# A change to a kernel

A Trainium2 kernel in Tile. Each change is traced through the code before it is run; then its result is given, and at the end why.

## The reference

~~~python
import numpy as np
import jax
import jax.numpy as jnp
def _softmax(x, axis=-1):
    return jax.nn.softmax(x, axis=axis)
def _gelu(x):
    return jax.nn.gelu(x, approximate=True)
def _silu(x):
    return jax.nn.silu(x)
def _sigmoid(x):
    return jax.nn.sigmoid(x)
def _layernorm(x, axis=-1, eps=1e-05):
    m = jnp.mean(x, axis=axis, keepdims=True)
    v = jnp.var(x, axis=axis, keepdims=True)
    return (x - m) / jnp.sqrt(v + eps)
def _scatter_add(tgt, idx, src, axis=0):
    return tgt.at[idx].add(src)
def _segment_sum(src, seg, n):
    return jax.ops.segment_sum(src, seg, n)
kernel_name = 'mk_xattn_ffn_d1_seqx_r2_9b4629'
def setup_inputs(seed: int=0):
    np.random.seed(seed)
    _w = jnp.asarray
    def _rec_inputs():
        import jax
        import jax.numpy as jnp
        _rk = jax.random.key(seed)
        x = -0.000125 + 0.9999 * jax.random.normal(jax.random.fold_in(_rk, 1), (8, 1024, 512), jnp.float32)
        _lenS = 1024 - jax.random.randint(jax.random.fold_in(_rk, 7), (8,), 0, max(1, 1024 // 4) + 1, jnp.int32)
        _lenS2 = 64 - jax.random.randint(jax.random.fold_in(_rk, 8), (8,), 0, max(1, 64 // 4) + 1, jnp.int32)
        _ctx_768P = jax.random.normal(jax.random.fold_in(_rk, 11), (8, 16, 384), jnp.float32)
        _ctx_768c = jax.random.dirichlet(jax.random.fold_in(_rk, 511), 0.3 * jnp.ones((16,), jnp.float32), (8, 64))
        _ctx_768t = jnp.einsum('bsk,bkd->bsd', _ctx_768c, _ctx_768P)
        _ctx_768t = _ctx_768t * jax.lax.rsqrt(jnp.mean(jnp.square(_ctx_768t)) + 1e-12) * 0.953939
        ctx_768 = 0.00272024 + 0.999456 * (_ctx_768t + 0.3 * jax.random.normal(jax.random.fold_in(_rk, 611), (8, 64, 384), jnp.float32))
        return (x, ctx_768)
    x, ctx_768 = _rec_inputs()
    def _L0_xattn_setup():
        import jax, jax.numpy as jnp
        import numpy as np
        QUERY_DIM = 512
        CONTEXT_DIM = 384
        HEADS = 8
        DIM_HEAD = 64
        INNER = HEADS * DIM_HEAD
        key = jax.random.key(seed)
        ks = jax.random.split(key, 7)
        B, S, L = (8, 2048, 77)
        x = jax.random.normal(ks[0], (B, S, QUERY_DIM), dtype=jnp.float32)
        context = jax.random.normal(ks[1], (B, L, CONTEXT_DIM), dtype=jnp.float32)
        Wq = jax.random.normal(ks[2], (QUERY_DIM, INNER), dtype=jnp.float32) * QUERY_DIM ** (-0.5)
        Wk = jax.random.normal(ks[3], (CONTEXT_DIM, INNER), dtype=jnp.float32) * CONTEXT_DIM ** (-0.5)
        Wv = jax.random.normal(ks[4], (CONTEXT_DIM, INNER), dtype=jnp.float32) * CONTEXT_DIM ** (-0.5)
        Wo = jax.random.normal(ks[5], (INNER, QUERY_DIM), dtype=jnp.float32) * INNER ** (-0.5)
        bo = jax.random.normal(ks[6], (QUERY_DIM,), dtype=jnp.float32) * 0.01
        return {'x': x, 'context': context, 'Wq': Wq, 'Wk': Wk, 'Wv': Wv, 'Wo': Wo, 'bo': bo}
    _L0_xattn_all = _L0_xattn_setup()
    _L0_xattn_in = {k: v for k, v in _L0_xattn_all.items() if k in ('Wq', 'Wk', 'Wv', 'Wo', 'bo')}
    del _L0_xattn_all
    def _L0_ffn_setup():
        import jax, jax.numpy as jnp
        import numpy as np
        HIDDEN = 512
        INNER = 2048
        def _weight_quant(w):
            scale = 1.0 / jnp.clip(jnp.mean(jnp.abs(w)), 1e-05)
            wq = jnp.clip(jnp.round(w * scale), -1.0, 1.0) / scale
            return w + jax.lax.stop_gradient(wq - w)
        def _act_quant(x):
            scale = 127.0 / jnp.clip(jnp.max(jnp.abs(x), axis=-1, keepdims=True), 1e-05)
            xq = jnp.clip(jnp.round(x * scale), -128.0, 127.0) / scale
            return x + jax.lax.stop_gradient(xq - x)
        def _bitlinear(x, w):
            return jnp.einsum('bsi,oi->bso', _act_quant(x), _weight_quant(w))
        key = jax.random.key(seed)
        k0, k1, k2, k3 = jax.random.split(key, 4)
        x = jax.random.normal(k0, (4, 1024, HIDDEN), dtype=jnp.float32)
        w_gate = jax.random.normal(k1, (INNER, HIDDEN), dtype=jnp.float32) / np.sqrt(HIDDEN)
        w_up = jax.random.normal(k2, (INNER, HIDDEN), dtype=jnp.float32) / np.sqrt(HIDDEN)
        w_down = jax.random.normal(k3, (HIDDEN, INNER), dtype=jnp.float32) / np.sqrt(INNER)
        return {'x': x, 'w_gate': w_gate, 'w_up': w_up, 'w_down': w_down}
    _L0_ffn_all = _L0_ffn_setup()
    _L0_ffn_in = {k: v for k, v in _L0_ffn_all.items() if k in ('w_gate', 'w_up', 'w_down')}
    del _L0_ffn_all
    return {'x': x, 'ctx_768': ctx_768, 'L0_xattn_Wq': _L0_xattn_in['Wq'], 'L0_xattn_Wk': _L0_xattn_in['Wk'], 'L0_xattn_Wv': _L0_xattn_in['Wv'], 'L0_xattn_Wo': _L0_xattn_in['Wo'], 'L0_xattn_bo': _L0_xattn_in['bo'], 'L0_ffn_w_gate': _L0_ffn_in['w_gate'], 'L0_ffn_w_up': _L0_ffn_in['w_up'], 'L0_ffn_w_down': _L0_ffn_in['w_down']}
def reference(x, ctx_768, L0_xattn_Wq, L0_xattn_Wk, L0_xattn_Wv, L0_xattn_Wo, L0_xattn_bo, L0_ffn_w_gate, L0_ffn_w_up, L0_ffn_w_down):
    import jax
    import jax.numpy as jnp
    def _L0_xattn_ref(x, context, Wq, Wk, Wv, Wo, bo):
        import jax, jax.numpy as jnp
        import numpy as np
        QUERY_DIM = 512
        CONTEXT_DIM = 384
        HEADS = 8
        DIM_HEAD = 64
        INNER = HEADS * DIM_HEAD
        B, S, _ = x.shape
        L = context.shape[1]
        scale = DIM_HEAD ** (-0.5)
        q = (x @ Wq).reshape(B, S, HEADS, DIM_HEAD).transpose(0, 2, 1, 3)
        k = (context @ Wk).reshape(B, L, HEADS, DIM_HEAD).transpose(0, 2, 1, 3)
        v = (context @ Wv).reshape(B, L, HEADS, DIM_HEAD).transpose(0, 2, 1, 3)
        attn = jnp.einsum('bhsd,bhld->bhsl', q, k) * scale
        attn = jax.nn.softmax(attn, axis=-1)
        out = jnp.einsum('bhsl,bhld->bhsd', attn, v)
        out = out.transpose(0, 2, 1, 3).reshape(B, S, INNER)
        return out @ Wo + bo
    def _L0_ffn_ref(x, w_gate, w_up, w_down):
        import jax, jax.numpy as jnp
        import numpy as np
        HIDDEN = 512
        INNER = 2048
        def _weight_quant(w):
            scale = 1.0 / jnp.clip(jnp.mean(jnp.abs(w)), 1e-05)
            wq = jnp.clip(jnp.round(w * scale), -1.0, 1.0) / scale
            return w + jax.lax.stop_gradient(wq - w)
        def _act_quant(x):
            scale = 127.0 / jnp.clip(jnp.max(jnp.abs(x), axis=-1, keepdims=True), 1e-05)
            xq = jnp.clip(jnp.round(x * scale), -128.0, 127.0) / scale
            return x + jax.lax.stop_gradient(xq - x)
        def _bitlinear(x, w):
            return jnp.einsum('bsi,oi->bso', _act_quant(x), _weight_quant(w))
        gate = jax.nn.silu(_bitlinear(x, w_gate))
        up = _bitlinear(x, w_up)
        return _bitlinear(gate * up, w_down)
    x = x + _L0_xattn_ref(_layernorm(x, axis=-1), ctx_768, L0_xattn_Wq, L0_xattn_Wk, L0_xattn_Wv, L0_xattn_Wo, L0_xattn_bo)
    x = x + _L0_ffn_ref(_layernorm(x, axis=-1), L0_ffn_w_gate, L0_ffn_w_up, L0_ffn_w_down)
    return x
_drawn_inputs = setup_inputs
def setup_inputs(seed=0):
    import zlib
    import numpy as np
    out = dict(_drawn_inputs(seed))
    spreads = {}
    factors = {'L0_xattn_bo': 5.807}
    for name, (base, spread) in spreads.items():
        noise = np.random.default_rng([zlib.crc32(name.encode()), seed]).standard_normal(out[name].shape)
        drawn = base * np.exp(spread * noise) if base else spread * noise
        out[name] = jnp.asarray(drawn.astype(out[name].dtype))
    for name, factor in factors.items():
        out[name] = (out[name] * factor).astype(out[name].dtype)
    return out
~~~

## The kernel

This version passes the check below.

~~~python
from contextlib import ExitStack
import concourse.bass as bass
import concourse.tile as tile
from concourse import mybir
from concourse.bass import ts
from concourse.masks import make_identity
from concourse._compat import with_exitstack
F32 = mybir.dt.float32
BF16 = mybir.dt.bfloat16
U16 = mybir.dt.uint16
AF = mybir.ActivationFunctionType
ALU = mybir.AluOpType
AX = mybir.AxisListType
PSUM = bass.MemoryType.PSUM
ET = mybir.EngineType
ALL = {ET.PE, ET.Activation, ET.DVE, ET.Pool, ET.SP}
P = 128
HEADS = 8
EPS = 1e-5
CLIP = 1e-5
MAGIC = 12582912.0
@with_exitstack
def xattn_ffn_kernel(
    ctx: ExitStack,
    tc: tile.TileContext,
    x: bass.AP,
    context: bass.AP,
    w_q: bass.AP,
    w_k: bass.AP,
    w_v: bass.AP,
    w_o: bass.AP,
    b_o: bass.AP,
    w_gate: bass.AP,
    w_up: bass.AP,
    w_down: bass.AP,
    out: bass.AP,
):
    nc = tc.nc
    B, S, D = x.shape
    L, C = context.shape[1:]
    FF = w_gate.shape[0]
    ND = D // P
    NC = C // P
    NF = FF // P
    NS = FF // 512
    BL = B * L
    NT = S // P
    NQ = NT // 2
    NU = B * NT
    LEAD = 6
    HALF = FF // 2
    assert D == 512 and L * 2 == P and D == HEADS * 64 and BL == 512
    const = ctx.enter_context(tc.tile_pool(name="const", bufs=1))
    apool = ctx.enter_context(tc.tile_pool(name="apool", bufs=1))
    small = ctx.enter_context(tc.tile_pool(name="small", bufs=4))
    fpool = ctx.enter_context(tc.tile_pool(name="fpool", bufs=2))
    ps_m = ctx.enter_context(tc.tile_pool(name="ps_m", bufs=2, space=PSUM))
    ps_g = ctx.enter_context(tc.tile_pool(name="ps_g", bufs=6, space=PSUM))
    ctx.enter_context(tc.manual_schedule(engines=ALL))
    def product(name):
        return ps_m.tile([P, 512], F32, tag="mm", name=name)
    def bank(name):
        return ps_g.tile([P, 512], F32, tag="gu", name=name)
    def transposed(name):
        return bank(name).rearrange("p (n m) -> p n m", n=ND)
    ident = const.tile([P, P], F32, name="ident")
    make_identity(nc, ident)
    magic = const.tile([P, 1], F32, name="magic")
    nc.vector.memset(magic, MAGIC)
    neg_half = const.tile([P, 1], F32, name="neg_half")
    nc.gpsimd.memset(neg_half, -0.5)
    wq_t = const.tile([P, ND, D], F32, name="wq_t")
    wo_sb = const.tile([P, ND, D], F32, name="wo_sb")
    bo_sb = const.tile([P, D], F32, name="bo_sb")
    k_t = const.tile([P, ND, BL], F32, name="k_t")
    v_t = const.tile([P, ND, BL], F32, name="v_t")
    wg_t = const.tile([P, NF, ND, P], BF16, name="wg_t")
    arena = const.tile([P, 2 * ND * FF], BF16, name="arena")
    wu_t = arena[:, : ND * FF].rearrange("p (n c f) -> p n c f", n=NF, c=ND)
    wd_t = arena[:, ND * FF :].rearrange("p (f d) -> p f d", f=NF)
    score_rooms = [const.tile([P, ND, 512], F32, name=f"score_w_{i}") for i in range(3)]
    value_rooms = [const.tile([P, ND, D], F32, name=f"value_w_{i}") for i in range(3)]
    x_room = const.tile([P, 12 * D], F32, name="x_room")
    ones = x_room[:, 10 * D :][:, :P]
    nc.vector.memset(ones, 1.0)
    ln_room = const.tile([P, 4 * D], F32, name="ln_room")
    room = const.tile([P, 6 * D * 2], F32, name="room")
    h_rooms = [room[:, ts(i, 2 * D)] for i in range(3)]
    hq_rooms = [room[:, 6 * D + i * D :][:, :D].bitcast(BF16) for i in range(2)]
    hq_t_rooms = [
        room[:, 8 * D + 2 * i * D :][:, : 2 * D].bitcast(BF16).rearrange("p (f t) -> p f t", f=NF)
        for i in range(2)
    ]
    LATE = NU - 10
    late_xq_t = score_rooms[2].bitcast(BF16).rearrange("p c (i t) -> p (c i) t", t=P)
    late_dq = value_rooms[2][:, 0, :]
    last_hq_t = value_rooms[2][:, 2:4, :].bitcast(BF16).rearrange("p c (f t) -> p (c f) t", t=P)
    w_step = const.tile([P, 3], F32, name="w_step")
    w_scale = const.tile([P, 3], F32, name="w_scale")
    x_in = x.rearrange("b (p q r) d -> b q p r d", p=P, q=NQ)
    x_out = out.rearrange("b (p q r) d -> b q p r d", p=P, q=NQ)
    x_tiles = {}
    def load_x(pair):
        t = x_room[:, ts(pair % 6, 2 * D)].rearrange("p (r d) -> p r d", r=2)
        nc.sync.dma_start(out=t, in_=x_in[pair // NQ, pair % NQ])
        x_tiles[pair] = t
    def x_tile(i):
        return x_tiles[i // 2][:, i % 2, :]
    at = 0
    def early(*shape):
        nonlocal at
        n = 2 * shape[0] * shape[1]
        t = arena[:, at : at + n].bitcast(F32).rearrange("p (n d) -> p n d", n=shape[0])
        at += n
        return t
    wk_sb = early(NC, D)
    wv_sb = early(NC, D)
    ctx_t = early(NC, BL)
    ctx_sb = early(BL // P, C)
    wq_sb = early(ND, D)
    def transpose_context(c):
        held["context", c] = pt = transposed(f"ctx_tp_{c}")
        for n in range(BL // P):
            nc.tensor.transpose(pt[:, n, :], ctx_sb[:, n, ts(c, P)], ident)
    def copy_context(c):
        nc.vector.tensor_copy(ctx_t[:, c, :], held["context", c].rearrange("p n m -> p (n m)"))
    early_cols, late_cols = slice(0, 2 * L), slice(2 * L, BL)
    def project_context(w_sb, j, cols, name):
        pm = bank(f"{name}_{j}")[:, : cols.stop - cols.start]
        for c in range(NC):
            nc.tensor.matmul(
                pm, lhsT=w_sb[:, c, ts(j, P)], rhs=ctx_t[:, c, cols],
                start=(c == 0), stop=(c == NC - 1),
            )
        held[name, j] = pm
    def copy_projected(to, j, cols, name, copy):
        copy(to[:, j, cols], held[name, j])
    def transpose_wq(j):
        held["wq", j] = pt = transposed(f"wq_tp_{j}")
        for n in range(ND):
            nc.tensor.transpose(pt[:, n, :], wq_sb[:, n, ts(j, P)], ident)
    def centre_wq(j):
        row = held["wq", j].rearrange("p n m -> p (n m)")
        st = small.tile([P, 6], F32, tag="st", name=f"st_wq_{j}")
        nc.vector.bn_stats(st, row)
        mv = small.tile([P, 2], F32, tag="mv", name=f"mv_wq_{j}", bufs=8)
        nc.vector.bn_aggr(mv, st)
        nc.vector.tensor_scalar(wq_t[:, j, :], row, mv[:, 0:1], None, ALU.subtract)
    score_w, value_w = {}, {}
    held = {}
    def score_products(two, c):
        for b in (2 * two, 2 * two + 1):
            score_w[b] = score_rooms[b % 3]
        pm = [bank(f"score_ps_{two}_{c}_{h}") for h in range(2)]
        for j in range(ND):
            for h in range(2):
                rows = slice(64 * h, 64 * h + 64)
                nc.tensor.matmul(
                    pm[h][:, ts(j, P)], lhsT=wq_t[rows, j, ts(c, P)],
                    rhs=k_t[rows, j, ts(two, 2 * L)], start=True, stop=True,
                )
        held["score", c] = pm
    def score_copies(two, c, h, copy):
        frm = held["score", c][h].rearrange("p (j b l) -> p b j l", j=ND, b=2)
        for b in range(2):
            to = score_w[2 * two + b][:, c, :].rearrange("p (j h l) -> p h j l", j=ND, h=2)
            copy(to[:, h], frm[:, b])
    def value_products(two, j):
        for b in (2 * two, 2 * two + 1):
            value_w[b] = value_rooms[b % 3]
        pm = [bank(f"value_ps_{two}_{j}_{h}") for h in range(2)]
        for h in range(2):
            rows = slice(64 * h, 64 * h + 64)
            nc.tensor.matmul(
                pm[h], lhsT=v_t[rows, j, ts(two, 2 * L)], rhs=wo_sb[rows, j, :],
                start=True, stop=True,
            )
        held["value", j] = pm
    def value_copies(two, j, h, copy):
        for b in range(2):
            to = value_w[2 * two + b][64 * h : 64 * h + 64, j, :]
            frm = held["value", j][h][64 * b : 64 * b + 64, :]
            if j == 0 and h == 0:
                nc.vector.tensor_tensor(to, frm, bo_sb[64 * b : 64 * b + 64, :], ALU.add)
            else:
                copy(to, frm)
    def norm_stats(src, name, gain):
        mv = mean_var(src, name)
        return mv, inverse_std(mv, name, gain)
    def mean_var(src, name):
        st = small.tile([P, 6], F32, tag="st", name=f"st_{name}")
        nc.vector.bn_stats(st, src)
        mv = small.tile([P, 2], F32, tag="mv", name=f"mv_{name}", bufs=8)
        nc.vector.bn_aggr(mv, st)
        return mv
    def inverse_std(mv, name, gain):
        ve = small.tile([P, 1], F32, tag="ve", name=f"ve_{name}")
        nc.gpsimd.tensor_scalar(ve, mv[:, 1:2], EPS, gain, ALU.add, ALU.mult)
        rs = small.tile([P, 1], F32, tag="rs", name=f"rs_{name}", bufs=8)
        nc.gpsimd.tensor_tensor(rs, ve, neg_half, ALU.pow)
        return rs
    def act_scale(am, steps, name, dq=None):
        step = small.tile([P, 1], F32, tag="step", name=f"step_{name}")
        nc.vector.tensor_scalar(step, am, CLIP, 1.0 / 127.0, ALU.max, ALU.mult)
        scale = small.tile([P, 1], F32, tag="scale", name=f"scale_{name}")
        nc.vector.reciprocal(scale, step)
        if dq is None:
            dq = small.tile([P, 2], F32, tag="dq", name=f"dq_{name}")
        n = steps.shape[1]
        nc.vector.tensor_scalar(dq[:, :n], steps, step, None, ALU.mult)
        return scale, dq
    def split(src, name):
        halves = apool.tile([P, 2, D], U16, tag=f"{name[0]}2", name=f"split_{name}")
        nc.gpsimd.tensor_copy(halves, src.bitcast(U16).rearrange("p (d h) -> p h d", h=2))
        halves_t = apool.tile([P, 2 * ND, P], U16, tag=f"{name[0]}2_t", name=f"split_t_{name}")
        nc.sync.dma_start_transpose(out=halves_t, in_=halves.rearrange("p h d -> p (h d)"))
        return halves_t
    def join(copy, halves_t, name):
        whole = apool.tile([P, ND, P], F32, tag=f"{name[0]}_t", name=f"{name[0]}_t_{name}")
        copy(
            whole.rearrange("p c t -> p (c t)").bitcast(U16).rearrange("p (m h) -> p h m", h=2),
            halves_t.rearrange("p (h c) t -> p h (c t)", h=2),
        )
        return whole
    class Attention:
        def __init__(self, i):
            self.i, self.b, self.name = i, i // NT, f"a{i}"
        def transpose_x(self):
            self.x = x_tile(self.i)
            self.pt = transposed(f"x_tp_{self.name}")
            for c in range(ND):
                nc.tensor.transpose(self.pt[:, c, :], self.x[:, ts(c, P)], ident)
        def copy_x(self):
            self.x_t = apool.tile([P, ND, P], F32, tag="x_t", name=f"x_t_{self.name}")
            nc.scalar.copy(self.x_t, self.pt)
        def split_x(self):
            self.x = x_tile(self.i)
            self.x2_t = split(self.x, f"x_{self.name}")
        def join_x(self):
            self.x_t = join(nc.scalar.copy, self.x2_t, f"x_{self.name}")
        def split_p(self):
            self.p2_t = split(self.p.rearrange("p h l -> p (h l)"), f"p_{self.name}")
        def join_p(self):
            self.p_t = join(nc.gpsimd.tensor_copy, self.p2_t, f"p_{self.name}")
        def stats(self):
            _, self.rs = norm_stats(x_tile(self.i), self.name, 64.0)
        def scores(self, chunks):
            if chunks[0] == 0:
                self.pm = product(f"scores_{self.name}")
            for c in chunks:
                nc.tensor.matmul(
                    self.pm, lhsT=self.x_t[:, c, :], rhs=score_w[self.b][:, c, :],
                    start=(c == 0), stop=(c == ND - 1),
                )
        def softmax(self, between):
            self.less_maximum()
            self.exponentials()
            between()
            self.sums()
            self.probabilities()
        def less_maximum(self):
            pm = self.pm.rearrange("p (h l) -> p h l", h=HEADS)
            mx = small.tile([P, HEADS], F32, tag="mx", name=f"mx_{self.name}")
            nc.vector.tensor_reduce(mx, pm, AX.X, ALU.max)
            self.p = apool.tile([P, HEADS, L], F32, tag="p", name=f"p_{self.name}", bufs=2)
            nc.vector.tensor_tensor(
                self.p, pm, mx.unsqueeze(2).to_broadcast([P, HEADS, L]), ALU.subtract
            )
        def exponentials(self):
            nc.scalar.activation(self.p, self.p, AF.Exp, scale=self.rs)
        def sums(self):
            sm = small.tile([P, HEADS], F32, tag="sm", name=f"sm_{self.name}")
            nc.vector.tensor_reduce(sm, self.p, AX.X, ALU.add)
            self.rc = small.tile([P, HEADS], F32, tag="rc", name=f"rc_{self.name}")
            nc.vector.reciprocal(self.rc, sm)
        def probabilities(self):
            rc = self.rc.unsqueeze(2).to_broadcast([P, HEADS, L])
            nc.gpsimd.tensor_tensor(self.p, self.p, rc, ALU.mult)
        def transpose_p(self):
            self.pt = transposed(f"p_tp_{self.name}")
            p = self.p.rearrange("p h l -> p (h l)")
            for j in range(ND):
                nc.tensor.transpose(self.pt[:, j, :], p[:, ts(j, P)], ident)
        def copy_p(self):
            self.p_t = apool.tile([P, ND, P], F32, tag="p_t", name=f"p_t_{self.name}")
            nc.scalar.copy(self.p_t, self.pt)
        def output(self, chunks):
            if chunks[0] == 0:
                self.pm = product(f"attn_{self.name}")
            for j in chunks:
                nc.tensor.matmul(
                    self.pm, lhsT=self.p_t[:, j, :], rhs=value_w[self.b][:, j, :],
                    start=(j == 0), stop=(j == ND - 1),
                )
        def residual(self):
            nc.vector.tensor_tensor(self.x, self.pm, self.x, ALU.add)
    class FeedForward:
        def __init__(self, i):
            self.i, self.name = i, f"f{i}"
            self.last = i == NU - 1
        def stats(self):
            self.x = x_tile(self.i)
            self.mv, self.rs = norm_stats(self.x, self.name, 1.0)
        def normalise(self):
            self.ln = ln_room[:, ts(self.i % 2, D)]
            nc.vector.tensor_scalar(
                self.ln, self.x, self.mv[:, 0:1], self.rs, ALU.subtract, ALU.mult
            )
        def scale_x(self):
            am = small.tile([P, 1], F32, tag="am", name=f"am_x_{self.name}")
            nc.vector.tensor_reduce(am, self.ln, AX.X, ALU.max, apply_absolute_value=True)
            late = late_dq[:, ts(self.i % 8, 2)] if self.i >= LATE else None
            self.scale, self.dq = act_scale(am, w_step[:, 0:2], f"x_{self.name}", late)
        def quantise_x(self):
            self.round_x()
            self.shrink_x()
            self.turn_x()
        def round_x(self):
            nc.scalar.activation(self.ln, self.ln, AF.Identity, bias=magic, scale=self.scale)
        def shrink_x(self):
            self.xq = fpool.tile([P, D], BF16, tag="xq", name=f"xq_{self.name}", bufs=1)
            nc.gpsimd.tensor_scalar(self.xq, self.ln, -MAGIC, 1.0, ALU.add, ALU.mult)
        def turn_x(self):
            if self.i >= LATE:
                self.xq_t = late_xq_t[:, ts(self.i % 8, ND), :]
            else:
                self.xq_t = fpool.tile([P, ND, P], BF16, tag="xq_t", name=f"xq_t_{self.name}")
            nc.sync.dma_start_transpose(out=self.xq_t, in_=self.xq)
        def gate_up(self, s):
            if s == 0:
                self.h, self.ps = [], {}
                n = 4 if self.last else 2
                self.am = small.tile([P, n], F32, tag="am_h", name=f"am_h_{self.name}")
            if s % 2 == 0:
                self.h.append(h_rooms[(2 * self.i + s // 2) % 3])
            pg = bank(f"g_{self.name}_{s}")
            pu = bank(f"u_{self.name}_{s}")
            for ps, w_t in ((pg, wg_t), (pu, wu_t)):
                for c in range(ND):
                    nc.tensor.matmul(
                        ps, lhsT=self.xq_t[:, c, :], rhs=w_t[:, ts(s, 4), c, :],
                        start=(c == 0), stop=(c == ND - 1),
                    )
            self.ps[s] = pg, pu
        def intermediate(self, s):
            pg, pu = self.ps[s]
            h = self.h[s // 2]
            sg = ln_room[:, 2 * D + s % 2 * D :][:, :D]
            nc.scalar.activation(sg, pg, AF.Silu, scale=self.dq[:, 0:1])
            nc.vector.scalar_tensor_tensor(
                h[:, ts(s % 2, 512)], pu, self.dq[:, 1:2], sg, ALU.mult, ALU.mult
            )
            if self.last:
                part = h[:, ts(s % 2, 512)]
                nc.vector.tensor_reduce(
                    self.am[:, s : s + 1], part, AX.X, ALU.max, apply_absolute_value=True
                )
            elif s % 2 == 1:
                nc.vector.tensor_reduce(
                    self.am[:, s // 2 : s // 2 + 1], h, AX.X, ALU.max, apply_absolute_value=True
                )
        def scale_h(self):
            am = small.tile([P, 1], F32, tag="am", name=f"am_{self.name}")
            nc.vector.tensor_reduce(am, self.am, AX.X, ALU.max)
            self.scale, self.dq = act_scale(am, w_step[:, 2:3], f"h_{self.name}")
        def quantise_h(self):
            self.hq_t = hq_t_rooms[self.i % 2]
            for i in range(2):
                h = self.h[i]
                nc.scalar.activation(h, h, AF.Identity, bias=magic, scale=self.scale)
                hq = hq_rooms[i]
                nc.gpsimd.tensor_scalar(hq, h, -MAGIC, 1.0, ALU.add, ALU.mult)
                nc.sync.dma_start_transpose(out=self.hq_t[:, ts(i, NF // 2), :], in_=hq)
        def output(self):
            pm = product(f"down_{self.name}")
            for f in range(NF):
                nc.tensor.matmul(
                    pm, lhsT=self.hq_t[:, f, :], rhs=wd_t[:, f, :],
                    start=(f == 0), stop=(f == NF - 1),
                )
            nc.vector.scalar_tensor_tensor(
                self.x, pm, self.dq[:, 0:1], self.x, ALU.mult, ALU.add
            )
            pair = self.i // 2
            if self.i == NU - 2:
                nc.sync.dma_start(out=x_out[pair // NQ, pair % NQ][:, 0, :], in_=self.x)
            elif self.i % 2 == 1:
                nc.sync.dma_start(out=x_out[pair // NQ, pair % NQ], in_=x_tiles[pair])
        def quantise_h_last(self):
            self.hq_t = last_hq_t
            h = self.h[0]
            for q in range(2):
                nc.scalar.activation(
                    h[:, ts(q, 512)], h[:, ts(q, 512)], AF.Identity, bias=magic, scale=self.scale
                )
            nc.vector.tensor_scalar(self.h[1], self.h[1], self.scale, MAGIC, ALU.mult, ALU.add)
            nc.vector.tensor_scalar(hq_rooms[1], self.h[1], -MAGIC, 1.0, ALU.add, ALU.mult)
            for q in range(2):
                nc.gpsimd.tensor_scalar(
                    hq_rooms[0][:, ts(q, 512)], h[:, ts(q, 512)], -MAGIC, 1.0, ALU.add, ALU.mult
                )
            for i in (1, 0):
                nc.sync.dma_start_transpose(
                    out=self.hq_t[:, ts(i, NF // 2), :], in_=hq_rooms[i]
                )
        def output_last(self):
            pm = [product(f"down_{self.name}_{n}")[:, : D // 2] for n in range(2)]
            halves = list(range(NF // 2, NF)), list(range(NF // 2))
            for part in halves:
                for n in range(2):
                    for f in part:
                        nc.tensor.matmul(
                            pm[n], lhsT=self.hq_t[:, f, :], rhs=wd_t[:, f, ts(n, D // 2)],
                            start=(f == halves[0][0]), stop=(f == halves[1][-1]),
                        )
            pair = self.i // 2
            for n in range(2):
                x = self.x[:, ts(n, D // 2)]
                nc.vector.scalar_tensor_tensor(x, pm[n], self.dq[:, 0:1], x, ALU.mult, ALU.add)
                nc.sync.dma_start(
                    out=x_out[pair // NQ, pair % NQ][:, 1, ts(n, D // 2)], in_=x
                )
    weights = [(w_gate, wg_t), (w_up, wu_t), (w_down, wd_t)]
    chunks = {}
    spare = [room[:, ts(i, 2048)] for i in range(3)]
    spare += [t.rearrange("p c d -> p (c d)") for t in (score_rooms[2], value_rooms[2], wq_sb)]
    spare += [x_room[:, 6 * D : 10 * D], ln_room]
    places = {0: (0, 1, 2, 3), 1: (4, 5, 6, 7), 2: (0, 1, 3, 4)}
    def load_chunk(n):
        i, c = divmod(n, 4)
        w = weights[i][0]
        t = spare[places[i][c]]
        if i < 2:
            nc.sync.dma_start(
                out=t.rearrange("p (n d) -> p n d", d=D),
                in_=w[ts(c, 4 * P), :].rearrange("(n p) d -> p n d", p=P),
            )
        else:
            nc.sync.dma_start(out=t, in_=w[ts(c, P), :])
        chunks[i, c] = t
    sums = [small.tile([P, 4], F32, tag=f"wsum_{i}", name=f"wsum_{i}", bufs=1) for i in range(3)]
    unused = arena[:, 6 * NC * D :][:, :2048]
    def chunk_sum(n, on_scalar):
        i, c = divmod(n, 4)
        t, to = chunks[i, c], sums[i][:, c : c + 1]
        if on_scalar:
            nc.scalar.activation(unused, t, AF.Abs, accum_out=to)
        else:
            nc.vector.tensor_reduce(to, t, AX.X, ALU.add, apply_absolute_value=True)
    def weight_total(i):
        held["total", i] = small.tile([P, 1], F32, tag="wtot", name=f"wtot_{i}")
        nc.vector.tensor_reduce(held["total", i], sums[i], AX.X, ALU.add)
    def spread_total(i):
        held["mean", i] = pm = product(f"wtot_ps_{i}")
        nc.tensor.matmul(pm[:, 0:1], lhsT=ones, rhs=held["total", i], start=True, stop=True)
    def weight_scale(i):
        nc.vector.tensor_scalar(
            w_step[:, i : i + 1], held["mean", i][:, 0:1], 1.0 / (FF * D), CLIP, ALU.mult, ALU.max
        )
        nc.vector.reciprocal(w_scale[:, i : i + 1], w_step[:, i : i + 1])
    def part(n):
        return chunks[n // 8, n % 8 // 2][:, ts(n % 2, 1024)]
    def round_half(n, on_scalar):
        scale = w_scale[:, n // 8 : n // 8 + 1]
        if on_scalar:
            nc.scalar.activation(part(n), part(n), AF.Identity, bias=magic, scale=scale)
        else:
            nc.vector.tensor_scalar(part(n), part(n), scale, MAGIC, ALU.mult, ALU.add)
    def shrink_half(n):
        tag = ("x2", "p2", "x2_t", "p2_t")[n % 4]
        held["half", n] = wq = apool.tile([P, 2 * D], BF16, tag=tag, name=f"wq_{n}")
        nc.gpsimd.tensor_scalar(wq, part(n), -MAGIC, 1.0, ALU.add, ALU.mult)
    def clip_half(n):
        wq = held["half", n]
        nc.vector.tensor_scalar(wq, wq, -1.0, 1.0, ALU.max, ALU.min)
    def turn_half(n):
        i, c, g = n // 8, n % 8 // 2, n % 2
        w_t = weights[i][1]
        if i < 2:
            to = w_t[:, 4 * c + 2 * g :][:, :2].rearrange("p n c f -> p (n c) f")
        else:
            to = w_t[:, ts(g, 8), ts(c, P)]
        nc.sync.dma_start_transpose(out=to, in_=held["half", n])
    att = [Attention(i) for i in range(NU)]
    ffn = [FeedForward(i) for i in range(NU)]
    both = list(range(ND // 2)), list(range(ND // 2, ND))
    every = list(range(ND))
    first_loads = [
        (ctx_sb, context.rearrange("b l c -> (b l) c").rearrange("(n p) c -> p n c", p=P)),
        (wk_sb, w_k.rearrange("(n p) d -> p n d", p=P)),
        (wq_sb, w_q.rearrange("(n p) d -> p n d", p=P)),
        (wv_sb, w_v.rearrange("(n p) d -> p n d", p=P)),
        (wo_sb, w_o.rearrange("(n p) d -> p n d", p=P)),
        (bo_sb, b_o.unsqueeze(0).partition_broadcast(P).rearrange("p o d -> p (o d)")),
    ]
    copies = {"a": nc.scalar.copy, "v": nc.vector.tensor_copy}
    def ffn_stats(part):
        f = ffn[0]
        if part == "a":
            f.x = x_tile(0)
            f.mv = mean_var(f.x, f.name)
        elif part == "b":
            f.rs = inverse_std(f.mv, f.name, 1.0)
        elif part == "c":
            f.normalise()
            f.scale_x()
        else:
            {"d": f.round_x, "e": f.shrink_x, "f": f.turn_x}[part]()
    def keep(table, i, value):
        table[i] = value
    means = {}
    kinds = {
        "load": lambda n: nc.sync.dma_start(out=first_loads[n][0], in_=first_loads[n][1]),
        "load_x": load_x,
        "chunk": load_chunk,
        "context": transpose_context,
        "copy_context": copy_context,
        "wq": transpose_wq,
        "centre_wq": centre_wq,
        "k": lambda j: project_context(wk_sb, j, early_cols, "k"),
        "copy_k": lambda j, e: copy_projected(k_t, j, early_cols, "k", copies[e]),
        "v": lambda j: project_context(wv_sb, j, early_cols, "v"),
        "copy_v": lambda j, e: copy_projected(v_t, j, early_cols, "v", copies[e]),
        "k_late": lambda j: project_context(wk_sb, j, late_cols, "k_late"),
        "copy_k_late": lambda j, e: copy_projected(k_t, j, late_cols, "k_late", copies[e]),
        "v_late": lambda j: project_context(wv_sb, j, late_cols, "v_late"),
        "copy_v_late": lambda j, e: copy_projected(v_t, j, late_cols, "v_late", copies[e]),
        "score": lambda c: score_products(0, c),
        "score_copies": lambda c, e: score_copies(0, c, "va".index(e), copies[e]),
        "value": lambda j: value_products(0, j),
        "value_copies": lambda j, e: value_copies(0, j, "va".index(e), copies[e]),
        "mean_var": lambda i: keep(means, i, mean_var(x_tile(i), f"a{i}")),
        "inverse_std": lambda i: setattr(att[i], "rs", inverse_std(means[i], f"a{i}", 64.0)),
        "transpose_x": lambda i: att[i].transpose_x(),
        "copy_x": lambda i: att[i].copy_x(),
        "scores": lambda i: att[i].scores(every),
        "maximum": lambda i: att[i].less_maximum(),
        "exp": lambda i: att[i].exponentials(),
        "sums": lambda i: att[i].sums(),
        "probabilities": lambda i: att[i].probabilities(),
        "transpose_p": lambda i: att[i].transpose_p(),
        "copy_p": lambda i: att[i].copy_p(),
        "attend": lambda i: att[i].output(every),
        "residual": lambda i: att[i].residual(),
        "sum": lambda n, e: chunk_sum(n, e == "a"),
        "total": weight_total,
        "spread": spread_total,
        "scale": weight_scale,
        "round": lambda n, e: round_half(n, e == "a"),
        "shrink": shrink_half,
        "clip": clip_half,
        "turn": turn_half,
        "ffn": ffn_stats,
    }
    order = """
        load.0 load.1 load.2 load_x.0 load.3 chunk.0 chunk.1 chunk.2 chunk.3 load.4 load.5
        load_x.1 chunk.4 context.0 context.2 copy_context.0 context.1 copy_context.2
        copy_context.1 k.0 k.3 copy_k.0.a k.1 copy_k.3.a wq.2 copy_k.1.a wq.1 centre_wq.2 wq.0
        k.2 k_late.0 centre_wq.1 v_late.3 copy_k.2.v centre_wq.0 transpose_x.0 sum.0.a
        k_late.2 mean_var.1 copy_k_late.0.v inverse_std.1 mean_var.0 copy_x.0 v.3 sum.1.a
        inverse_std.0 wq.3 v_late.0 centre_wq.3 chunk.5 chunk.6 chunk.7 load_x.2
        copy_v_late.3.a copy_v.3.a sum.2.v score.0 copy_k_late.2.a copy_v_late.0.a score.1
        score_copies.0.a score_copies.0.v score.2 score_copies.1.a score_copies.1.v sum.3.a
        score.3 score_copies.2.v k_late.1 score_copies.3.v score_copies.2.a total.0
        score_copies.3.a spread.0 copy_k_late.1.a scale.0 scores.0 round.1.v round.0.a
        round.6.v round.5.a shrink.0 round.7.v round.4.v round.2.a shrink.1 transpose_x.1
        clip.0 v.0 maximum.0 copy_x.1 turn.0 shrink.2 value.3 sum.4.a clip.1 scores.1 chunk.8
        clip.2 turn.1 value_copies.3.v value_copies.3.a turn.2 mean_var.2 copy_v.0.a exp.0
        mean_var.3 inverse_std.2 value.0 sum.5.a maximum.1 inverse_std.3 transpose_x.2
        k_late.3 sums.0 value_copies.0.a value_copies.0.v probabilities.0 v_late.1 copy_x.2
        exp.1 mean_var.4 copy_k_late.3.a round.3.a sums.1 scores.2 inverse_std.4 mean_var.5
        sum.6.a shrink.3 copy_v_late.1.v sum.7.v shrink.4 chunk.9 sum.8.a transpose_x.3
        shrink.5 transpose_p.0 v.1 clip.3 clip.4 v.2 turn.3 shrink.6 copy_v.1.a total.1
        copy_p.0 clip.5 value.1 maximum.2 copy_v.2.a probabilities.1 copy_x.3 turn.5 spread.1
        value_copies.1.a value.2 inverse_std.5 value_copies.1.v turn.4 sum.9.a scores.3
        shrink.7 value_copies.2.v chunk.10 clip.6 value_copies.2.a scale.1 turn.6 round.10.v
        round.9.a attend.0 round.8.v round.12.a round.13.v shrink.8 round.15.v exp.2 shrink.9
        round.11.v sum.10.a transpose_x.4 residual.0 transpose_p.1 shrink.10 chunk.11 v_late.2
        sums.2 round.14.a clip.9 probabilities.2 clip.8 maximum.3 copy_x.4 turn.9 copy_p.1
        clip.7 turn.8 exp.3 attend.1 copy_v_late.2.v ffn.a turn.7 sum.11.a sums.3 clip.10
        probabilities.3 turn.10 total.2 transpose_p.2 residual.1 spread.2 shrink.11 copy_p.2
        scale.2 scores.4 round.17.v round.19.a shrink.12 clip.11 round.16.a turn.11 clip.12
        shrink.13 round.18.a turn.12 clip.13 shrink.14 attend.2 maximum.4 round.22.a turn.13
        shrink.15 clip.14 round.21.a turn.14 shrink.16 clip.15 round.23.a transpose_p.3
        residual.2 turn.15 ffn.b transpose_x.5 clip.16 copy_p.3 shrink.17 copy_x.5 turn.16
        ffn.c attend.3 exp.4 shrink.18 load_x.3 round.20.a clip.17 shrink.19 ffn.d clip.18
        turn.17 sums.4 ffn.e scores.5 clip.19 turn.18 probabilities.4 residual.3 mean_var.6
        shrink.20 turn.19 ffn.f clip.20 shrink.21 transpose_p.4 maximum.5 transpose_x.6
        copy_p.4 turn.20 shrink.22 copy_x.6 attend.4 clip.21 exp.5 shrink.23 clip.22 turn.21
        sums.5 inverse_std.6 turn.22 clip.23 probabilities.5 turn.23 residual.4
    """
    for entry in order.split():
        kind, n, *on = entry.split(".")
        kinds[kind](int(n) if n.isdigit() else n, *on)
    loaded = LEAD // 2 + 1
    def quantised(k):
        first = NU - 11
        if k < first:
            return [k + 1]
        if k < first + 3:
            return [first + 1 + 2 * (k - first), first + 2 + 2 * (k - first)]
        return [k + 4] if k + 4 < NU - 1 else []
    def downs(k):
        late = NU - 7
        if k < late:
            return [k - 1] if k > 0 else []
        return {late: [], NU - 1: [NU - 3, NU - 2], NU: [NU - 1]}.get(k, [k - 2])
    for k in range(NU + 1):
        f = ffn[k] if k < NU else None
        a = att[k + LEAD] if k + LEAD < NU else None
        prev = att[k + LEAD - 1] if k + LEAD - 1 < NU else None
        after = att[k + LEAD + 1] if k + LEAD + 1 < NU else None
        quant, extra = ([ffn[i] for i in quantised(k)] + [None, None])[:2]
        if not a:
            quant, extra = None, quant
        if k % 2 == 0 and loaded < NU // 2:
            load_x(loaded)
            loaded += 1
        if k > 0 and a:
            ffn[k - 1].quantise_h()
        if a:
            nc.scalar.preload_act_table(AF.Exp)
        if quant:
            quant.stats()
        if after:
            if k > 0:
                after.split_x()
            after.stats()
        if a:
            a.scores(every)
        def between():
            if k == 0:
                after.copy_x()
            nc.scalar.preload_act_table(AF.Silu)
            if quant:
                quant.normalise()
        if k == 0:
            prev.transpose_p()
            prev.copy_p()
            after.transpose_x()
        if a:
            a.softmax(between)
            a.split_p()
        if quant:
            quant.scale_x()
        if prev and a:
            prev.output(both[0])
        if f:
            f.gate_up(0)
            f.intermediate(0)
        if quant:
            quant.quantise_x()
        if after and k > 0:
            after.join_x()
        if prev and a:
            prev.output(both[1])
            prev.residual()
        if extra:
            extra.stats()
        if f:
            f.gate_up(1)
            f.intermediate(1)
            if not a:
                ffn[k - 1].quantise_h()
        if prev and not a:
            prev.output(every)
            prev.residual()
        if extra:
            extra.normalise()
        if k == NU - 5:
            ffn[NU - 1].normalise()
        if k == NU - 4:
            ffn[NU - 1].scale_x()
        if f:
            f.gate_up(2)
            f.intermediate(2)
        if extra:
            extra.scale_x()
        if f:
            f.gate_up(3)
            f.intermediate(3)
        if extra:
            extra.quantise_x()
        if k == NU - 4:
            ffn[NU - 1].quantise_x()
        if k == NU - 6:
            ffn[NU - 1].stats()
        if a:
            a.join_p()
        if f:
            f.scale_h()
            if f.last:
                f.quantise_h_last()
        if a:
            two, at = divmod(a.i, 2 * NT)
            if two + 1 < B // 2:
                if 8 <= at < 12:
                    score_products(two + 1, at - 8)
                    for h in range(2):
                        score_copies(two + 1, at - 8, h, nc.scalar.copy)
                elif 12 <= at:
                    value_products(two + 1, at - 12)
                    for h in range(2):
                        value_copies(two + 1, at - 12, h, nc.scalar.copy)
        for i in downs(k):
            if i == NU - 1:
                ffn[i].output_last()
            else:
                ffn[i].output()
_INS = [
    "x", "ctx_768", "L0_xattn_Wq", "L0_xattn_Wk", "L0_xattn_Wv", "L0_xattn_Wo", "L0_xattn_bo",
    "L0_ffn_w_gate", "L0_ffn_w_up", "L0_ffn_w_down",
]
_OUTS = [((8, 1024, 512), "float32")]
def kernel(**inputs):
    import numpy as _np
    import concourse.bacc as _bacc
    import concourse.tile as _tile
    from concourse import mybir as _mybir
    from concourse.bass_utils import run_bass_kernel_spmd as _run
    nc = _bacc.Bacc("TRN2", target_bir_lowering=False, num_devices=1)
    arrays, args = {}, []
    for name in _INS:
        a = _np.ascontiguousarray(inputs[name])
        arrays[f"in_{name}_dram"] = a
        args.append(nc.dram_tensor(f"in_{name}_dram", a.shape, _mybir.dt.from_np(a.dtype), kind="ExternalInput").ap())
    for i, (shape, dtype) in enumerate(_OUTS):
        dt = _mybir.dt.from_np(_np.dtype(dtype))
        args.append(nc.dram_tensor(f"out_{i}_dram", shape, dt, kind="ExternalOutput").ap())
    with _tile.TileContext(nc) as tc:
        xattn_ffn_kernel(tc, *args)
    r = _run(nc, [arrays], core_ids=[0])
    got = tuple(r.results[0][f"out_{i}_dram"] for i in range(len(_OUTS)))
    return got[0]
~~~

## The check

Each version is built for the chip and then run in the instruction-level simulator with its race detector on. The run must end, and the outputs must be finite and agree with the reference within bounds. A version can fail by a data race, a semaphore race, a deadlock, NaN or inf, wrong values, a read of memory that it has not written, or a refusal by the build. The simulator fills memory that was never written with NaN and refuses most reads of bytes that still belong to an earlier tile. Tile gives a tile its slot at its first write; tiles of one tag take their slots in the order in which the code first writes them, while other ready work may be reordered; a deadlock over slots is found when the kernel is built. The race detector takes semaphore waits and drains, with what follows from them, as order. Queue order serves between TensorE's matmuls and transposes, except in the row-tile case below; on another engine it does not order a compute instruction's write after an earlier compute instruction's read, whatever the distance. It also counts as data races, when nothing orders them, two engines on one PSUM bank and 32-partition quadrant, reads included; two matmuls from different row tiles of one tiling mode into one bank and quadrant; and two Pool instructions in which different Q7 cores both read or both write the same 16 partitions, the cores being counted from each operand's start partition. A wait on an engine's compute instruction covers its earlier compute instructions. Most reads of SBUF or PSUM bytes last written under another tensor's name are refused, padding included.

## Change 1, to the kernel above

~~~diff
--- before.py
+++ after.py
@@ -95,6 +95,7 @@
     late_xq_t = score_rooms[2].bitcast(BF16).rearrange("p c (i t) -> p (c i) t", t=P)
     late_dq = value_rooms[2][:, 0, :]
     last_hq_t = value_rooms[2][:, 2:4, :].bitcast(BF16).rearrange("p c (f t) -> p (c f) t", t=P)
+    wd8 = const.tile([P, 256], mybir.dt.float8e4, name="wd8")
     w_step = const.tile([P, 3], F32, name="w_step")
     w_scale = const.tile([P, 3], F32, name="w_scale")
     x_in = x.rearrange("b (p q r) d -> b q p r d", p=P, q=NQ)
@@ -410,7 +411,7 @@
                 for n in range(2):
                     for f in part:
                         nc.tensor.matmul(
-                            pm[n], lhsT=self.hq_t[:, f, :], rhs=wd_t[:, f, ts(n, D // 2)],
+                            pm[n], lhsT=self.hq_t[:, f, :], rhs=wd8 if (n,f)==(0,9) else wd_t[:, f, ts(n, D // 2)],
                             start=(f == halves[0][0]), stop=(f == halves[1][-1]),
                         )
             pair = self.i // 2
@@ -593,6 +594,7 @@
         kind, n, *on = entry.split(".")
         kinds[kind](int(n) if n.isdigit() else n, *on)
     loaded = LEAD // 2 + 1
+    nc.vector.tensor_copy(wd8, wd_t[:, 9, :256], saturate=False)
     def quantised(k):
         first = NU - 11
         if k < first:
~~~

### Trace

1. Hunk one adds `wd8`, a `const` tile of [128, 256] `float8e4` (256 B per partition, bufs=1). Hunk two changes the moving operand of one `output_last` matmul: (n, f) = (0, 9) reads `wd8` in place of `wd_t[:, 9, 0:256]`. Hunk three adds one VectorE cast, `nc.vector.tensor_copy(wd8, wd_t[:, 9, :256], saturate=False)`, after the `order` loop and before the `k` loop. No PSUM bank, tag or hand-written semaphore changes.

2. Does `wd8` still fit? Const bytes: `ident` 512, `magic` and `neg_half` 64 padded, `wq_t` and `wo_sb` 16384, `bo_sb` 2048, `k_t` and `v_t` 16384, `wg_t` 16384, `arena` 32768, score and value rooms 49152, `x_room` 24576, `ln_room` 8192, `room` 24576, `w_step` and `w_scale` 64. That is 191104, or 191360 with `wd8`.

3. `apool`: x2, p2, x2_t, p2_t, x_t, p_t at 2048 each and p twice 2048 make 16384. `fpool`: xq 1024 plus two xq_t make 3072. `small`: nine four-slot tags other than st, am_h and wtot (ve, step, scale, dq, mx, sm, rc, am counted here are eight) need a recount: the four-slot tags are st, ve, step, scale, dq, mx, sm, rc, am, am_h, wtot.

4. Corrected count: eleven tags of 128 B make 1408, mv and rs with eight slots make 512, three wsum make 96, so `small` is 2016. The total is 191360 + 16384 + 3072 + 2016 = 212832. The Trainium skill's SBUF page gives about 208 KiB usable, 224 less the 16 KiB descriptor scratch; 208 KiB is 212992. The tile fits, if only just, provided no unprinted reservation takes more than the difference.

5. Are the copied bytes written by then? `turn_half` writes `w_t[:, ts(g, 8), ts(c, P)]` for i = 2. Row f = 9 lies in g = 1; columns 0 to 255 are c = 0 and 1, so the writers are n = 17 and n = 19. `turn.17` and `turn.19` both stand in `order`, ahead of the copy. Tile records the read after write on `arena` and makes VectorE wait for those DMA completions.

6. Could that wait close a cycle? `turn.17` needs `clip.17`, and `turn.19` needs `clip.19`; both are VectorE instructions issued earlier. The transposes sit on the sync queue behind work already issued. Nothing before them needs anything after the new copy, so the wait ends.

7. Do the values survive? The weights are rounded by `MAGIC`, shrunk, and clipped by `tensor_scalar(wq, wq, -1.0, 1.0, ALU.max, ALU.min)`. Every element is -1, 0 or 1, exact in fp8e4, so saturation never matters. The dequantisation scale is applied later through `self.dq`, unchanged.

8. Is the operand swap right? The first half runs f = 8..15 for n = 0, then n = 1. Trip f = 8 has `start`, f = 9 with n = 0 reads `wd8`, f = 10 reads `wd_t` again, and f = 7 at the end has `stop`. `ts(0, 256)` is columns 0 to 255, the same as the copied ones. Shapes are lhsT [128, 128], rhs [128, 256], output 256 fp32 columns in one bank. With n = 1 the operand stays `wd_t[:, 9, 256:512]`.

9. Is a bf16 stationary against an fp8 moving operand legal? LDWEIGHTS is an instruction apart from MATMUL. The TensorE page says fp8 without DoubleRow runs at bf16 speed, and fp8-only operands are asked for under DoubleRow, which is not set. For this mixture the Trainium skill does not say more; no printed line requires equal dtypes. The products are integers of at most 127, accumulated in fp32.

10. Is `wd8` ordered and kept? It is a tile of its own with one writer, covering all 256 columns, and one reader. Tile orders TensorE behind the VectorE copy. `arena`'s down half has no later writer, so no later write can meet the copy's read. The copy is SBUF to SBUF with one input, legal on VectorE, and its neighbours there do not write `wd8`.

11. The riskiest points are the thin margin and the builder's view of the mixed dtypes and `saturate=False`; either would surface as a build refusal. The riskiest new access is the `wd8` matmul, closed by `clip_half` for values and by the single copy placed after `turn.19` for order. The forecast is a pass.

Verdict before the run: it passes the check (chance of passing: 77 in 100).

### Result

The version passed the check.

## Why change 1 passed

A near version produced NaN or inf:

~~~text
NonfiniteError: score_w_2_93 has 2424 nan elements, 3.69873046875%
~~~

From that version to this one:

~~~diff
--- before.py
+++ after.py
@@ -96,4 +96,5 @@
     late_dq = value_rooms[2][:, 0, :]
     last_hq_t = value_rooms[2][:, 2:4, :].bitcast(BF16).rearrange("p c (f t) -> p (c f) t", t=P)
+    wd8 = const.tile([P, 256], mybir.dt.float8e4, name="wd8")
     w_step = const.tile([P, 3], F32, name="w_step")
     w_scale = const.tile([P, 3], F32, name="w_scale")
@@ -376,5 +377,5 @@
             for f in range(NF):
                 nc.tensor.matmul(
-                    pm, lhsT=self.hq_t[:, f, :], rhs=wd8[:, f, :],
+                    pm, lhsT=self.hq_t[:, f, :], rhs=wd_t[:, f, :],
                     start=(f == 0), stop=(f == NF - 1),
                 )
@@ -411,5 +412,5 @@
                     for f in part:
                         nc.tensor.matmul(
-                            pm[n], lhsT=self.hq_t[:, f, :], rhs=wd_t[:, f, ts(n, D // 2)],
+                            pm[n], lhsT=self.hq_t[:, f, :], rhs=wd8 if (n,f)==(0,9) else wd_t[:, f, ts(n, D // 2)],
                             start=(f == halves[0][0]), stop=(f == halves[1][-1]),
                         )
@@ -594,6 +595,5 @@
         kinds[kind](int(n) if n.isdigit() else n, *on)
     loaded = LEAD // 2 + 1
-    wd8 = score_rooms[2].rearrange("p a b -> p (a b)").bitcast(mybir.dt.float8e4).rearrange("p (f d) -> p f d", f=NF)
-    nc.vector.tensor_copy(wd8, wd_t, saturate=False)
+    nc.vector.tensor_copy(wd8, wd_t[:, 9, :256], saturate=False)
     def quantised(k):
         first = NU - 11
~~~

The place most likely to break was the memory behind `wd8`. Its copy must last from the end of the `order` loop to `output_last`, the last step of the kernel. `wd8 = const.tile([P, 256], mybir.dt.float8e4, name="wd8")` gives it bytes that nothing else writes, and the `tensor_copy` fills all 256 columns after `turn.17` and `turn.19`. The ternaries -1, 0 and 1 are exact in fp8.

The near version made `wd8` a bitcast of `score_rooms[2]` and read it in every `output`. At k = 2, `a.i` is 8, so `score_products(1, 0)` sets `score_w[2]` to that room and the scalar copies fill `score_w[2][:, 0, :]`: 2048 bytes, exactly rows f = 0 to 3 of 512 fp8 each. `ffn[1].output()` follows and, in the code's order, is the first to read fp32 score bytes as fp8. The message fits: 2424 / 0.0369873046875 = 65536 = 128 × 512, one `wd8[:, f, :]` operand.

The deciding rule, from the code: `score_rooms[b % 3]` is rewritten for later batches, so nothing written before the `k` loop and kept to the end may live there. The passing kernel reads `wd_t`, in the half of `arena` that has no writer after `turn.23`.

The trace in hindsight. Step 10 decided it: `wd8` has its own tile, one writer and no later writer over the source. Steps 5, 7 and 8 close order, values and columns.

Step 3 is false: "nine four-slot tags other than st, am_h and wtot"; there are eight (ve, step, scale, dq, mx, sm, rc, am), eleven with those three, as step 4 then counts. The sum recounts to 191360 + 16384 + 3072 + 2016 = 212832, just under the page's about 208 KiB.

The result settles step 4's doubt about an unprinted reservation, and those of steps 9 and 11 about a bf16 `lhsT` with an fp8 `rhs` and `saturate=False`, as far as build and simulator go. A chip run of that mixture: not run.

To carry over. When a change keeps a copied weight for later matmuls, find every later writer of the memory behind it up to its last read, above all in rotating rooms such as `score_rooms[b % 3]`; then check that the values are exact in the narrower dtype.
